# A change to a kernel

A Trainium2 kernel in raw Bass. Each change is traced through the code before it is run; then its result is given, and at the end why.

## The inputs

The reference program's inputs, by name, type and shape:

~~~text
x: float32 [1, 1024, 128]
ctx_768: float32 [1, 6404, 96]
L0_xattn_Wq: float32 [128, 128]
L0_xattn_bq: float32 [128]
L0_xattn_Wk: float32 [96, 128]
L0_xattn_bk: float32 [128]
L0_xattn_Wv: float32 [96, 128]
L0_xattn_bv: float32 [128]
L0_ffn_Wg: float32 [8, 128]
L0_ffn_ln_scale: float32 [8, 128]
L0_ffn_ln_bias: float32 [8, 128]
L0_ffn_W1: float32 [8, 128, 32]
L0_ffn_b1: float32 [8, 32]
L0_ffn_W2: float32 [8, 32, 128]
L0_ffn_b2: float32 [8, 128]
L1_xattn_Wq: float32 [128, 512]
L1_xattn_Wk: float32 [96, 512]
L1_xattn_Wv: float32 [96, 512]
L1_xattn_Wo: float32 [512, 128]
L1_xattn_bo: float32 [128]
L1_ffn_gw: float32 [128, 32]
L1_ffn_gb: float32 [32]
L1_ffn_w1: float32 [32, 128, 64]
L1_ffn_b1: float32 [32, 64]
L1_ffn_w3: float32 [32, 128, 64]
L1_ffn_b3: float32 [32, 64]
L1_ffn_w2: float32 [32, 64, 128]
L1_ffn_b2: float32 [32, 128]
L1_ffn_sw1: float32 [128, 128]
L1_ffn_sb1: float32 [128]
L1_ffn_sw3: float32 [128, 128]
L1_ffn_sb3: float32 [128]
L1_ffn_sw2: float32 [128, 128]
L1_ffn_sb2: float32 [128]
~~~

## The kernel

This version passes the check below. Parts that the changes do not touch are left out, as marked.

~~~python
from contextlib import ExitStack
import concourse.bass as bass
from concourse import mybir
F32 = mybir.dt.float32
F32R = mybir.dt.float32r
BF16 = mybir.dt.bfloat16
U32 = mybir.dt.uint32
ALU = mybir.AluOpType
ACT = mybir.ActivationFunctionType
AX = mybir.AxisListType.X
P = 128
TOK = 1024
# ... lines 13 to 16 left out
CD = 96
KT = 126
TILES = 51
# ... lines 20 to 25 left out
HEADS = 8
HD = 64
# ... lines 28 to 47 left out
FIRST_PAIRS, FIRST_KP = ((0, 1), (2, 3), (6, 7)), 4
GT = 4
GROUPS_H = -(-TILES // GT)
STEPS = TT // 2
TWO_STEPS = GROUPS_H // 2 * STEPS
FIRST_STEPS = TWO_STEPS + STEPS
KEYS_AT = (3, 6, 8, 10, 13, 15, 18, 20, 22, 24)
QUERIES_FIRST = (16, 21)
LOWEST = -3.0e38
EARLY = (3, 3, 5)
# ... lines 58 to 66 left out
RING = 16
AHEAD = RING - 1
PROBS = 2 * GT
LAST_ROWS = KEYS - (TILES - 1) * KT
def group_tiles(c):
    return min(GT, TILES - c * GT)
def rows_of(t):
    return LAST_ROWS if t == TILES - 1 else KT
def block_tiles(b):
    return range(b * GT, b * GT + group_tiles(b))
def projected_in(h, b):
    group = GROUPS_H * h + b + AHEAD
    return group if group < GROUPS_H * HEADS else None
def group_parts(g):
    n = group_tiles(g % GROUPS_H)
# ... lines 82 to 90 left out
def key_bank(g):
    return FIRST_KP + g % 2 if g < EARLY[0] else FIRST_KP
def steps_in(h, b):
    group = GROUPS_H * h + b + AHEAD - 1
    if group >= GROUPS_H * HEADS:
        return [], [], []
    steps = [group * STEPS + i for i in range(STEPS)]
    middle = [GROUPS_H * STEPS + b] if h == 0 and b < STEPS else []
# ... lines 99 to 103 left out
def by_vector(h, t):
    return h == HEADS - 1 or t % GT == GT - 1
def vector_done(h, t):
    before = h * (TILES // GT)
    return before + (max(t, 1) if h == HEADS - 1 else (t + 1) // GT)
def vector_adds(h, t):
    before = h * (TILES // GT)
    return before + (max(t, 1) if h == HEADS - 1 else t // GT + 1)
def build_program(nc, x, ctx_rows, ctx_t, a_wq, a_bq, a_wkt, a_bk, a_wv, a_bv,
# ... lines 113 to 116 left out
    with ExitStack() as ctx:
# ... lines 118 to 126 left out
        ps = ctx.enter_context(nc.psum_tensor("ps", [P, 8, HALF], F32))
# ... lines 128 to 154 left out
        wv1_f = v_mem[0:CD, 2 * TOK:2 * TOK + HEADS * HD]
# ... lines 156 to 159 left out
        in_x, in_a, in_wv, in_f0, in_c, in_f1 = (sem(f"in_{n}") for n in ("x", "a", "wv", "f0", "c", "f1"))
# ... lines 161 to 169 left out
        a_q, a_qsb, a_qhi, a_qlo, a_rows, a_chi, a_clo, a_wvs, a_qcopy, a_acczero, a_o, a_out, a_rsum, a_x = (
# ... lines 171 to 178 left out
        ring_rows = sem("ring_rows")
        c_qproj, c_qhi, c_qlo, c_qlow, c_kp, c_khi, c_kfull = (
            sem(f"c_{n}") for n in ("qproj", "qhi", "qlo", "qlow", "kp", "khi", "kfull"))
        a_ones = sem("a_ones")
        c_klo_first, c_klo = sem("c_klo_first"), sem("c_klo")
# ... lines 184 to 210 left out
        pmax, pmin, qmax, qmin, keep = (over_ctx(TT, GROUPS) for _ in range(5))
        x3_t = over_ctx(TOK)
        with ExitStack() as first:
# ... lines 214 to 223 left out
            wv1_hi = sb_a("wv1_hi", [P, HEADS * HD], F32R)
# ... lines 225 to 254 left out
        rows_hi, rows_lo = (w[0:KT, 0:CH * P].rearrange("p (j c) -> p j c", j=CH)[:, :, 0:CD + 1] for w in (wv1_hi, wv1_lo))
        with ExitStack() as second:
            def sb_b(name, shape, dt=F32):
                return second.enter_context(nc.sbuf_tensor(name, shape, dt))
            ring = sb_b("ring", [P, RING, GT, 2, KT], F32R)
# ... lines 260 to 263 left out
            chunk_max = sb_b("chunk_max", [P, 2, TT, GROUPS_H])
# ... lines 265 to 289 left out
        def f32(ap):
            return ap.bitcast(F32)
# ... lines 292 to 295 left out
        def context_lo(eng, first, end, done):
            part = slice(first, end)
            eng.wait_ge(a_chi, (end - 1) // CHUNKS + 1)
            eng.tensor_tensor(keys_hl[0:CD, part, 1, :], ctx_f.rearrange("p (n k) -> p n k", k=KT)[:, part, :],
                              f32(keys_hl[0:CD, part, 0, :]), ALU.subtract).then_inc(done, 1)
# ... lines 301 to 305 left out
        def _(sp):
# ... lines 307 to 311 left out
            for q in range(CH):
                part = slice(q * CHUNKS * KT, (q + 1) * CHUNKS * KT)
                sp.dma_start(ctx_f[:, part], ctx_t[:, part]).then_inc(in_ctx[q], 16)
                if q == 0:
                    sp.dma_start(wv1_f, c_wv_in).then_inc(in_wv, 16)
# ... lines 317 to 345 left out
            def next_weights(h):
                sp.wait_ge(c_qproj, 2 * (h - 1))
                sp.dma_start(wq1[:, h % 2, :], c_wq_in[h]).then_inc(c_wq[h % 2], 16)
                sp.wait_ge(c_kp, GROUPS_H * (h - 1))
# ... lines 350 to 383 left out
        def _(pool):
# ... lines 385 to 401 left out
            pool.wait_ge(ln_out, TT)
            context_lo(pool, 0, CLO_FIRST, a_clo)
            pool.wait_ge(a_wvs, 1)
            pool.wait_ge(a_clo, 1)
            pool.tensor_tensor(wv1_lo[0:CD, :], wv1_f, f32(wv1_hi[0:CD, :]), ALU.subtract).then_inc(a_wvs, 1)
            pool.wait_ge(a_wvs, 2)
            context_lo(pool, CLO_FIRST, CHUNKS, a_clo)
            for q in range(1, CH):
                pool.wait_ge(a_clo, q + 1)
                context_lo(pool, q * CHUNKS, (q + 1) * CHUNKS, a_clo)
            pool.wait_ge(a_clo, CH + 1)
            pool.wait_ge(a_qhi, 2)
            pool.tensor_copy(q_shift[0:CD, :], f32(q_max[0:CD, :])).then_inc(a_qcopy, 1)
            pool.wait_ge(a_qcopy, 1)
            pool.tensor_copy(q_pad[0:CD, :], f32(q_max[0:CD, :])).then_inc(a_qcopy, 1)
            pool.wait_ge(a_qcopy, 2)
            pool.wait_ge(a_qlo, 1)
            pool.tensor_tensor(q_all[0:CD, :], q_raw, f32(q_max[0:CD, :]), ALU.subtract).then_inc(a_qlo, 1)
            pool.memset(f32(keys_hl[CD:P, :, 1, :]), 0.0).then_inc(a_rows, 1)
            pool.wait_ge(a_rows, 6)
            pool.memset(f32(keys_hl[CD:CD + 1, TILES - 1, 1, PAD_AT:KT]), 1.0).then_inc(a_rows, 1)
            pool.wait_ge(a_qlo, 2)
            with pool.Fori(0, CHUNKS) as g:
                k1 = pool.snap(g + 1)
                for j in range(CH):
                    pool.wait_ge(a_rhi[j], k1)
                    pool.wait_ge(a_lo[(j - 1) % CH], k1 if j else g)
                    pool.tensor_tensor(rows_lo[:, j, :], vslot[:, j, 0:CD + 1], f32(rows_hi[:, j, :]),
                                       ALU.subtract).then_inc(a_lo[j], 1)
            pool.wait_ge(attended[CH - 1], CHUNKS)
            pool.memset(f32(q_low[0:HD, :, :]), 0.0).then_inc(ring_rows, 1)
# ... lines 433 to 439 stand in the diff
                    pool.tensor_tensor(x_tok[:, :, :], x_tok[:, :, :], bo1[:, :].unsqueeze(1).to_broadcast([P, TT, D]),
                                       ALU.add).then_inc(c_bo, 1)
                    pool.wait_ge(c_bo, 1)
                if g == AHEAD - 1:
                    pool.memset(f32(ring[0:HD, g:RING, :, 1, :]), 0.0).then_inc(ring_rows, 1)
                    pool.wait_ge(ring_rows, 2 * g + 2)
                    pool.memset(f32(ring[0:TT, g:RING, :, 1, :]), 1.0).then_inc(ring_rows, 1)
                else:
# ... lines 448 to 453 stand in the diff
                    pool.wait_ge(ln_out, 2 * TT)
                pool.tensor_tensor(ring[HD:P, g, 0:n, 1, :], k_full[:, g % 2, 0:n, :], f32(ring[HD:P, g, 0:n, 0, :]),
                                   ALU.subtract).then_inc(c_klo_first, 1)
            def normalize(h):
                pool.wait_ge(c_turn, 80 * h + 80)
                pool.wait_ge(c_acc, h + 1)
                pool.tensor_tensor(acc[:, h % BATCH, :], acc[:, h % BATCH, :], spread_sums[:, h % 2, :],
                                  ALU.mult).then_inc(c_rden, 1)
            def queries_lo(h, half):
                raw = spread_sums[half * HD:(half + 1) * HD, (h + 1) % 2, :]
                pool.wait_ge(c_kept, queries_kept(h))
                if half == 0:
                    pool.wait_ge(c_qhi, 2 * h + 2)
                    hi = q_heads[0:HD, h % 3, cols(half)]
                else:
                    pool.wait_ge(c_qlow, h + 1)
                    hi = q_low[HD:P, h % 3, cols(half)]
                pool.tensor_tensor(q_heads[HD:P, h % 3, cols(half)], raw, f32(hi), ALU.subtract).then_inc(c_qlo, 1)
            for h in range(HEADS):
                sums = psums[:, h % 2, :]
                for t in range(1, TILES):
                    if t == 4 * GT + 2 and h:
                        pool.wait_ge(c_sum, adds_to(h, t - 1))
                        normalize(h - 1)
                        pool.wait_ge(c_rden, 2 * h)
                    if t in (8 * GT, 10 * GT) and h + 2 < HEADS:
                        half = (t // GT - 8) // 2
                        pool.wait_ge(c_sum, adds_to(h, t - 1))
                        queries_lo(h + 2, half)
                        pool.wait_ge(c_qlo, 2 * (h + 2) + half + 1)
                    n, r = TILES * h + t, rows_of(t)
                    width = HALF if by_vector(h, t) else TOK
                    pool.wait_ge(c_exped, 2 * n + 2)
                    if t == 1:
                        if h >= 2:
                            pool.wait_ge(c_sums, h - 1)
                        if h == 0:
                            pool.wait_ge(c_klo_first, AHEAD)
# ... lines 492 to 498 left out
                    pool.wait_ge(c_sum, adds_to(h, TILES - 1))
                    pool.wait_ge(c_sumd, vector_done(h, TILES - 1))
                    pool.tensor_tensor(sums[:, HALF:TOK], sums[:, HALF:TOK], psums_v[:, h % 2, :], ALU.add).then_inc(c_sum, 1)
            pool.wait_ge(c_attended, TILES * HEADS)
            pool.wait_ge(c_sum, adds_to(HEADS - 1, TILES - 1))
            pool.memset(f32(spread1[2 * E1:3 * E1, :, :]), 0.0).then_inc(g_b2, 1)
            pool.wait_ge(g_b2, 2)
            pool.tensor_tensor(b2_parts[2 * E1:3 * E1, :], b2_1[:, :], f32(b2_parts[0:E1, :]), ALU.subtract).then_inc(g_b2, 1)
            pool.wait_ge(g_b2, 3)
            for m in range(PAIRS1):
                pool.wait_ge(g_whi, m + 1)
                pool.tensor_tensor(w_parts[:, m % W_SLOTS, 1, :], pair_w[:, m, 0:2 * P], f32(w_parts[:, m % W_SLOTS, 0, :]),
                                   ALU.subtract).then_inc(g_wlo, 1)
        @block.scalar
        def _(act):
            def std_of(n, twice=False):
                act.wait_ge(ln_var, n + 1)
                if twice:
                    act.activation(std[:, :], mean_var[:, :, 1], ACT.Sqrt, bias=eps2_col[:, :],
                                   scale=1.0 + EPS).then_inc(ln_std, 1)
                else:
                    act.activation(std[:, :], mean_var[:, :, 1], ACT.Sqrt, bias=eps_col[:, :]).then_inc(ln_std, 1)
            def turned(n, dst):
                act.wait_ge(tr_psum, 2 * n + 1)
                act.copy(dst[:, 0:HALF], ps[:, 6, :]).then_inc(tr_act, 1)
            act.wait_ge(consts, 4)
            act.activation(first_std[:, :], zero_col[:, :], ACT.Sqrt, bias=eps_col[:, :])
            std_of(0)
            turned(0, xn_t)
            def context_hi(q):
                part = slice(q * CHUNKS, (q + 1) * CHUNKS)
                act.wait_ge(in_ctx[q], 16)
# ... lines 531 to 541 stand in the diff
                act.wait_ge(a_vproj[j], g + 1)
                if g:
                    act.wait_ge(a_vout[j], 16 * g)
                act.copy(v_stage[:, j, :], ps[0:KT, 4 + j, :]).then_inc(a_vevac[j], 1)
                if n in (1, 5):
                    context_hi(n // 4 + 1)
            act.activation(first_std[:, :], zero_col[:, :], ACT.Exp)
            def exp0(jj, kv, kp):
                act.wait_ge(a_padd[jj], kp)
                act.wait_ge(a_plo0[jj], kp)
                for half in range(2):
                    u = 2 * jj + half
                    act.wait_ge(scored[u], kv)
                    act.activation(probs0[:, jj, cols(half)], ps[0:KT, u, :], ACT.Exp, scale=float(D) ** -0.5)
            def exp0_hi(jj, kv, kp):
                for half in range(2):
                    u = 2 * jj + half
                    act.wait_ge((a_av0, attended)[half][(jj - 1) % CH], kv if jj else kp)
                    act.activation(p_hi[:, cols(half)], ps[0:KT, u, :], ACT.Exp,
                                   scale=float(D) ** -0.5).then_inc(exped[u], 1)
            def exp_tiles(k, k1, k2):
                exp0(1, k1, k)
                exp0_hi(0, k1, k)
                exp0(2, k1, k)
                exp0_hi(1, k1, k)
                if k2 is not None:
                    exp0(0, k2, k1)
                exp0_hi(2, k1, k)
            exp0(0, 1, 0)
            with act.Fori(0, CHUNKS - 1) as g:
                exp_tiles(g, act.snap(g + 1), act.snap(g + 2))
# ... lines 573 to 583 stand in the diff
                         ps[HD:P, key_bank(g), 0:n * KT].rearrange("p (n k) -> p n k", k=KT)).then_inc(c_kfull, 1)
            act.wait_ge(in_f0, 16 * 9)
            act.copy(spread0_r[:, :, :], spread0[:, :, :]).then_inc(f_w, 1)
            for j in range(CH):
                act.wait_ge(a_vout[j], 16 * CHUNKS)
            k_first(0)
            std_of(1, twice=True)
            for g in range(1, EARLY[0]):
                k_first(g)
            turned(1, xn_t)
            for g in range(EARLY[0], EARLY[1]):
                k_first(g)
            act.wait_ge(f_biassb, 1)
            for n in range(2 * G0):
                g, half = n // 2, n % 2
                if n == 2:
                    act.wait_ge(f_pe, PE_MASK)
                    for part in range(2):
                        ins = act.copy(mask_r[:, cols(part)], ps[0:E0, B_MASK[part], :])
                    ins.then_inc(f_masktsb, 1)
                act.wait_ge(f_pe, PE_HIDDEN[n])
                act.activation(hid0[:, g, cols(half)], ps[:, B_HIDDEN[n], :], ACT.Gelu, bias=hb0[:, g:g + 1]).then_inc(f_gelu, 1)
            for g in range(EARLY[1], EARLY[2] - 1):
                k_first(g)
            std_of(2)
            k_first(EARLY[2] - 1)
            turned(2, xn_t)
            def q_hi(h, half, bank):
                act.wait_ge(c_qproj, 2 * h + half + 1)
                act.copy(q_heads[:, h % 3, cols(half)], ps[:, bank, :]).then_inc(c_qhi, 1)
            def q_rows(h):
                act.wait_ge(c_qhi, 2 * h + 2)
                act.copy(q_low[HD:P, h % 3, :], f32(q_heads[0:HD, h % 3, :])).then_inc(c_qlow, 1)
            def k_hi_parts(g, bank):
                act.wait_ge(c_kp, g + 1)
                for part, tiles in group_parts(g):
                    for half in range(2):
                        ins = act.copy(ring[half * HD:(half + 1) * HD, g % RING, tiles, 0, :],
                                       ps[part * HD:(part + 1) * HD, bank, 0:(tiles.stop - tiles.start) * KT]
                                       .rearrange("p (n k) -> p n k", k=KT))
                ins.then_inc(c_khi, 1)
            def acc_out(h):
                act.wait_ge(c_attended, TILES * (h + 1))
                if h >= BATCH:
                    act.wait_ge(c_out, 1)
                act.copy(acc[:, h % BATCH, :], ps[:, B_ACC, :]).then_inc(c_acc, 1)
            def sums_out(h):
                act.wait_ge(c_sums, h + 1)
                act.copy(spread_sums[:, h % 2, :], ps[:, B_SUMS[h], :]).then_inc(c_kept, 1)
            def queries_out(h):
                act.wait_ge(c_qproj, 2 * h + 2)
                if h >= 3:
                    act.wait_ge(c_rden, 2 * (h - 2))
                act.copy(spread_sums[:, (h + 1) % 2, :], ps[:, B_QUERIES, :]).then_inc(c_kept, 1)
            def queries_hi(h, low):
                act.wait_ge(c_kept, queries_kept(h))
                for half in range(2):
                    dst = q_low[HD:P, h % 3, cols(half)] if low else q_heads[0:HD, h % 3, cols(half)]
                    ins = act.copy(dst, spread_sums[half * HD:(half + 1) * HD, (h + 1) % 2, :])
                    if not low:
                        ins.then_inc(c_qhi, 1)
                if low:
                    ins.then_inc(c_qlow, 1)
            for half in range(2):
                q_hi(0, half, FIRST_PAIRS[2][half])
            q_rows(0)
            for n in range(FIRST_STEPS):
                if n < TWO_STEPS:
                    first = FIRST_PAIRS[2 * n % 3][0]
                    act.wait_ge(c_max, 4 * n + 2)
                    if n >= 2:
# ... lines 655 to 661 stand in the diff
            act.activation(first_std[:, :], zero_col[:, :], ACT.Exp)
            def exps(h, t):
                n, r = TILES * h + t, rows_of(t)
                if t % GT == 0:
                    h0, t0 = divmod(n + len(block_tiles(t // GT)) - 1 - PROBS, TILES)
                    if h0 < 0:
                        act.wait_ge(c_klo_first, AHEAD)
                    else:
                        act.wait_ge(c_sum, adds_to(h0, t0))
                        if vector_done(h0, t0):
                            act.wait_ge(c_sumd, vector_done(h0, t0))
                for half in range(2):
                    u = 2 * n + half
                    act.wait_ge(c_scored, u + 1)
                    act.activation(probs[0:r, n % PROBS, cols(half)], ps[0:r, score_bank(t, half), :], ACT.Exp,
                                   scale=float(HD) ** -0.5).then_inc(c_exped, 1)
            for h in range(HEADS):
                for b in range(GROUPS_H):
                    if b == 0 and h:
                        acc_out(h - 1)
                    for t in block_tiles(b):
                        exps(h, t)
                    g = projected_in(h, b)
                    if g is not None:
                        k_hi_parts(g, B_KEYS)
                    if b == 1 and h:
                        sums_out(h - 1)
                    if b == QUERIES_AT and h + 2 < HEADS:
                        queries_out(h + 2)
                    if b in (QUERIES_AT + 1, QUERIES_AT + 2) and h + 2 < HEADS:
                        queries_hi(h + 2, b == QUERIES_AT + 2)
            acc_out(HEADS - 1)
            def w_hi(m):
# ... lines 695 to 697 left out
                act.copy(w_parts[:, m % W_SLOTS, 0, :], pair_w[:, m, 0:2 * P]).then_inc(g_whi, 1)
            act.wait_ge(in_f1, 16 * 5)
            act.copy(spread1[0:2 * E1, :, :], spread_raw[0:2 * E1, :, :])
            for part in range(2):
                ins = act.copy(b2_parts[part * E1:(part + 1) * E1, :], b2_1[:, :])
# ... lines 703 to 708 left out
            act.copy(x_hi[:, 0:HALF], ps[:, B_TURN, :]).then_inc(g_xhi, 1)
            act.wait_ge(tr_psum, 8)
            act.copy(xn_t[:, HALF:TOK], ps[:, B_TURN + 1, :]).then_inc(tr_act, 1)
            act.copy(x_hi[:, HALF:TOK], ps[:, B_TURN + 1, :]).then_inc(g_xhi, 1)
# ... lines 713 to 723 left out
            def gates_out(half):
                for part in (0, 2):
                    act.copy(cw_parts[part * E1:(part + 1) * E1, cols(half)],
                             ps[0:E1, B_CHOICE + half, :]).then_inc(g_cwtsb, 1)
            for k in range(ITEMS):
                silu_of(k)
                if k < AHEAD_UP:
                    act.copy(gate_way[:, k, :], ps[:, UP_BANKS[up_set(k)][1], :]).then_inc(g_out, 1)
# ... lines 732 to 738 left out
        def _(dve):
            def layernorm(n, src, dst):
# ... lines 741 to 753 left out
                for t in range(TT):
                    dve.tensor_scalar(dst[:, t, :], src[:, t, :], mean_var[:, t, 0:1], rstd[:, t:t + 1],
                                      ALU.subtract, ALU.mult).then_inc(ln_out, 1)
# ... lines 757 to 791 left out
            def probs_lo(j, k1):
                for half in range(2):
                    dve.wait_ge(exped[2 * j + half], k1)
                    dve.tensor_tensor(p_lo[:, cols(half)], probs0[:, j, cols(half)], f32(p_hi[:, cols(half)]),
                                      ALU.subtract).then_inc((a_plo0, a_padd)[half][j], 1)
# ... lines 797 to 863 left out
            def q_lo(h, half, bank):
                dve.wait_ge(c_qhi, 2 * h + half + 1)
                q = q_heads[HD:P, h % 3, cols(half)]
                dve.tensor_tensor(q, ps[HD:P, bank, :], f32(q), ALU.subtract).then_inc(c_qlo, 1)
            def k_lo(g, bank):
                dve.wait_ge(c_khi, g + 1)
                for part, tiles in group_parts(g):
                    rows = slice(part * HD, (part + 1) * HD)
                    ins = dve.tensor_tensor(ring[HD:P, g % RING, tiles, 1, :],
                                            ps[rows, bank, 0:(tiles.stop - tiles.start) * KT]
                                            .rearrange("p (n k) -> p n k", k=KT),
                                            f32(ring[rows, g % RING, tiles, 0, :]), ALU.subtract)
                ins.then_inc(c_klo, 1)
            def maxima(step, count, banks):
                g, i = step // STEPS, 2 * (step % STEPS)
                h, c = divmod(g, GROUPS_H)
                dve.wait_ge(c_max, 2 * count + 2)
                dve.tensor_reduce(chunk_max[:, h % 2, i:i + 2, c], ps[:, banks[0]:banks[1] + 1, 0:group_tiles(c) * KT], AX,
                                  ALU.max).then_inc(c_reduced, 1)
            def row_maxima(h, count):
                dve.wait_ge(c_reduced, count)
                groups = chunk_max[:, h % 2, :, :] if h else chunk_max[:, 0, :, 0:GROUPS_H:2]
# ... lines 886 to 907 left out
                for half in range(2):
                    tiles = slice(half * (TT // 2), (half + 1) * (TT // 2))
                    ins = dve.tensor_tensor(x_tok[:, tiles, :],
                                            ps[:, PAIRS[1][half], :].rearrange("p (t d) -> p t d", d=D),
                                            x_tok[:, tiles, :], ALU.add)
                ins.then_inc(c_x, 1)
            def add_last_output():
                dve.wait_ge(c_rden, 2 * HEADS - 1)
                for t in range(TT):
                    u, half = divmod(t, 2)
                    t = half * (TT // 2) + u
                    dve.wait_ge(c_out, 3 + u // 2)
                    ins = dve.scalar_tensor_tensor(out=x_tok[:, t, :], in0=ps[:, LAST_OUT[u // 2][half], tile_cols(u)],
                                                   scalar=rden[:, t:t + 1], in1=x_tok[:, t, :], op0=ALU.mult, op1=ALU.add)
                ins.then_inc(c_x, 1)
            def first_maxima(n):
                dve.wait_ge(c_max, 4 * n + 4 if n < TWO_STEPS else 2 * (n + TWO_STEPS) + 2)
                c, i = 2 * (n // STEPS), 2 * (n % STEPS)
                if n >= TWO_STEPS:
                    first = FIRST_PAIRS[(n + TWO_STEPS) % 3][0]
                    dve.tensor_reduce(chunk_max[:, 0, i:i + 2, c], ps[:, first:first + 2, 0:group_tiles(c) * KT], AX,
                                      ALU.max).then_inc(c_reduced, 1)
                else:
                    dve.wait_ge(c_over, n + 1)
                    for half in range(2):
                        extra = beyond[:, n % 2, half, :]
                        dve.tensor_tensor_reduce(out=extra, in0=ps[:, FIRST_PAIRS[(2 * n + 1) % 3][half], 0:GT * KT], in1=extra,
                                                 scale=1.0, scalar=LOWEST, op0=ALU.add, op1=ALU.max,
                                                 accum_out=chunk_max[:, 0, i + half, c:c + 1]).then_inc(c_reduced, 1)
            for half in range(2):
                dve.wait_ge(c_qhi, half + 1)
# ... lines 939 to 946 stand in the diff
            shift(0, B_AUX)
            def add_rows(h, t):
                n, r = TILES * h + t, rows_of(t)
                first = 1 if h == HEADS - 1 else GT - 1
                sums, new = psums_v[:, h % 2, :], probs[0:KT, n % PROBS, HALF:TOK]
                dve.wait_ge(c_exped, 2 * n + 2)
                if t > first:
                    dve.wait_ge(c_sumd, vector_adds(h, t) - 1)
                    dve.tensor_tensor(sums[0:r, :], sums[0:r, :], new[0:r, :], ALU.add).then_inc(c_sumd, 1)
                    return
                if h >= 2:
                    dve.wait_ge(c_sums, h - 1)
                if h < HEADS - 1:
                    dve.tensor_copy(sums, new).then_inc(c_sumd, 1)
                else:
                    dve.tensor_tensor(sums, probs[0:KT, (n - 1) % PROBS, HALF:TOK], new, ALU.add).then_inc(c_sumd, 1)
            count = GROUPS_H * STEPS
            for h in range(HEADS):
                for b in range(GROUPS_H):
                    before, middle, behind = steps_in(h, b)
                    for k, step in enumerate(before):
                        maxima(step, count + k, PAIRS[k])
                    if h == HEADS - 1:
                        for t in block_tiles(b)[:2]:
                            if t:
                                add_rows(h, t)
                    if (h, b) == (BATCH, BATCH_AT):
                        add_outputs(0)
                    if b == GROUPS_H - 1 and h + 1 < HEADS:
                        shift(h + 1, B_SHIFT)
                    count += len(before)
# ... lines 978 to 987 left out
                    if b == GROUPS_H - 2 and h + 1 < HEADS:
# ... lines 989 to 1003 left out
            for half in range(2):
                dve.wait_ge(g_xhi, half + 1)
                dve.tensor_tensor(x_lo[:, cols(half)], ps[:, B_TURN_V + half, :], f32(x_hi[:, cols(half)]),
                                  ALU.subtract).then_inc(g_xlo, 1)
# ... lines 1008 to 1019 left out
            dve.tensor_tensor(gp, gl, over(gm, TT, E1), ALU.subtract).then_inc(g_exp, 1)
# ... lines 1021 to 1044 left out
            link(dve.tensor_tensor(gp.rearrange("p t (g m) -> p t g m", m=E1 // GROUPS), members,
                                   over(keep, TT, GROUPS, E1 // GROUPS), ALU.subtract))
# ... lines 1047 to 1069 left out
            for half in range(2):
                dve.wait_ge(g_cwtsb, 2 * half + 2)
                dve.tensor_tensor(cw_parts[E1:2 * E1, cols(half)], ps[0:E1, B_CHOICE + half, :],
                                  f32(cw_parts[0:E1, cols(half)]), ALU.subtract).then_inc(g_spread_ready, 1)
            for k in range(2, 4):
                joined(k)
            for j in range(ITEMS - 2):
                weighted(j)
                if j + 4 < AHEAD_UP:
                    joined(j + 4)
                if j + AHEAD_UP < ITEMS:
                    joined(j + AHEAD_UP)
            for half in range(2):
                dve.wait_ge(g_y, ITEMS - 1 + half)
                dve.tensor_scalar(x3_t[:, cols(half)], ps[:, B_Y + half, :], sb2[:, :], None, ALU.add).then_inc(g_fin[half], 1)
        @block.tensor
        def _(pe):
            def turn(n, src, layernorm=None):
                for t in range(TT):
                    if layernorm is not None:
                        pe.wait_ge(ln_out, layernorm * TT + t + 1)
                    ins = pe.transpose(ps[:, 6 + t // 4, tile_cols(t % 4)], src[:, t, :], ident[:, :])
                    if t % 4 == 3:
                        ins.then_inc(tr_psum, 1)
            def idle(n, bank, width=P):
                for _ in range(n):
                    pe.matmul(ps[:, bank, 0:width], ident[:, :], ident[:, 0:width], start=True, stop=True)
            def turn_idling(n, src, layernorm, bank):
                for t in range(TT):
                    pe.wait_ge(ln_out, layernorm * TT + t + 1)
                    ins = pe.transpose(ps[:, 6 + t // 4, tile_cols(t % 4)], src[:, t, :], ident[:, :])
                    if t % 4 == 3:
                        ins.then_inc(tr_psum, 1)
                    if t < TT - 1:
                        idle(1, bank, HD)
            def turned(n):
# ... lines 1106 to 1112 stand in the diff
            pe.wait_ge(in_a, 16 * 6)
            for half in range(2):
                pe.wait_ge((tr_act, tr_dve)[half], 1)
                pe.matmul(ps[:, 3 + half, :], wq0[:, :], xn_t[:, cols(half)], start=True, stop=True).then_inc(a_q, 1)
            for half in range(2):
                pe.wait_ge(a_qsb, half + 1)
                pe.matmul(ps[0:CD + 1, 6 + half, :], wkt0[:, :], q0_t[:, cols(half)], start=True, stop=True).then_inc(a_q, 1)
            def values0(n):
                g, j = divmod(n, CH)
                if n == 0:
                    pe.wait_ge(a_wvs, 2)
                if n in (0, CLO_FIRST, CHUNKS, 2 * CHUNKS):
                    pe.wait_ge(a_clo, (0, CLO_FIRST, CHUNKS, 2 * CHUNKS).index(n) + 1)
                if n == CH - 1:
                    pe.wait_ge(a_qlo, 1)
                if g:
                    pe.wait_ge(a_vevac[j], g)
                v = ps[0:KT, 4 + j, :]
                pe.matmul(v, keys_hl[0:CD, n, 0, :], wv1_hi[0:CD, :], start=True, stop=False)
                pe.matmul(v, keys_hl[0:CD, n, 0, :], wv1_lo[0:CD, :], start=False, stop=False)
                pe.matmul(v, keys_hl[0:CD, n, 1, :], wv1_hi[0:CD, :], start=False, stop=True).then_inc(a_vproj[j], 1)
            pe.wait_ge(a_ones, 2)
            pe.wait_ge(a_rows, 1)
            for g in range(CHUNKS):
                for i in range(TT):
                    if g == 0 and i % (TT // 2) == 0:
                        pe.wait_ge(a_qhi, 2 * i // TT + 1)
                    if i == 0:
                        pe.wait_ge(a_chi, (g * CH + CH - 1) // CHUNKS + 1)
                    pair = (TT * g + i) // 2
                    if i % 2 == 0 and pair >= 2:
# ... lines 1144 to 1149 stand in the diff
                values0(n)
            pe.wait_ge(c_found, 1)
            pe.wait_ge(a_vevac[0], CHUNKS)
            for t in range(TT):
                ins = pe.matmul(ps[CD:CD + 1, B_MAX + t // 4, tile_cols(t % 4)], row_max[:, t:t + 1], neg_ident[:, :],
                                start=True, stop=True)
            ins.then_inc(c_row, 1)
            values0(TILES - 1)
            def scores0(jj, kv, kp, first=False):
                pe.wait_ge(slot_keys[jj], kv)
                for half in range(2):
                    u = 2 * jj + half
                    if first:
                        pe.wait_ge(shifted, half + 1)
                    pe.wait_ge(exped[u], kp)
                    s = ps[0:KT, u, :]
                    pe.matmul(s, kslot[0:CD + 1, jj, 0, :], q_shift[0:CD + 1, cols(half)], start=True, stop=False)
                    pe.matmul(s, kslot[0:CD, jj, 0, :], q_all[0:CD, cols(half)], start=False, stop=False)
                    pe.matmul(s, kslot[0:CD + 1, jj, 1, :], q_pad[0:CD + 1, cols(half)], start=False,
                              stop=True).then_inc(scored[u], 1)
            def attend0(j, k1):
                pe.wait_ge(a_lo[j], k1)
                for half in range(2):
                    o = ps[0:CD + 1, 6 + half, :]
                    pe.wait_ge((a_plo0, a_padd)[half][j], k1)
                    pe.matmul(o, rows_hi[:, j, :], p_hi[:, cols(half)], start=False, stop=False, skip_group_check=True)
                    pe.matmul(o, rows_lo[:, j, :], p_hi[:, cols(half)], start=False, stop=False, skip_group_check=True)
                    pe.matmul(o, rows_hi[:, j, :], p_lo[:, cols(half)], start=False, stop=False,
                              skip_group_check=True).then_inc((a_av0, attended)[half][j], 1)
            pe.wait_ge(a_qlo, 2)
            def chunk0(k, k1, k2):
                scores0(2, k1, k)
                attend0(0, k1)
                if k2 is not None:
                    scores0(0, k2, k1)
                attend0(1, k1)
                if k2 is not None:
                    scores0(1, k2, k1)
                attend0(2, k1)
            scores0(0, 1, 0, first=True)
            scores0(1, 1, 0)
            pe.wait_ge(a_vevac[CH - 1], CHUNKS)
            pe.wait_ge(a_acczero, 1)
            with pe.Fori(0, CHUNKS - 1) as g:
                chunk0(g, pe.snap(g + 1), pe.snap(g + 2))
            chunk0(CHUNKS - 1, CHUNKS, None)
            pe.wait_ge(a_o, 2)
            for t in range(TT):
                ins = pe.matmul(ps[:, t % 4, (t // 4) * 256:(t // 4) * 256 + D + 1], o0[:, tile_cols(t)], wv0[:, :],
                                start=True, stop=True)
            ins.then_inc(a_out, 1)
            def k_proj(g):
                h, c = divmod(g, GROUPS_H)
                if c == 0:
# ... lines 1204 to 1210 stand in the diff
                at, width = c * GT * KT, group_tiles(c) * KT
                pe.matmul(ps[:, key_bank(g), 0:width], wk1[:, h % 2, :], ctx_f[:, at:at + width], start=True,
                          stop=True).then_inc(c_kp, 1)
            pe.wait_ge(f_w, 3)
            pe.wait_ge(consts, 1)
            for g in range(G0):
                ins = pe.matmul(ps[:, B_AUX, g:g + 1], w1b[:, tile_cols(g)], ones[:, 0:1], start=True, stop=True)
            ins.then_inc(f_pe, 1)
            for g in range(EARLY[0]):
                k_proj(g)
            pe.wait_ge(a_x, 1)
            idle(5, B_HIDDEN[2])
            turn_idling(1, xn, 1, B_HIDDEN[2])
            idle(3, B_HIDDEN[2])
            turned(1)
            pe.wait_ge(in_f0, 16 * 9)
            for t in range(TT):
                ins = pe.matmul(ps[:, B_LOGITS, t * E0:(t + 1) * E0], xn_t[:, tile_cols(t)], wgt, start=True, stop=True)
            ins.then_inc(f_pe, 1)
            def hidden(n):
                g, half = n // 2, n % 2
                pe.matmul(ps[:, B_HIDDEN[n], :], w1s[:, tile_cols(g)], xn_t[:, cols(half)], start=True, stop=True).then_inc(f_pe, 1)
            for n in range(2):
                hidden(n)
            for g in range(EARLY[0], EARLY[1]):
                k_proj(g)
            pe.wait_ge(f_step, 5)
            for t in range(TT):
                ins = pe.transpose(ps[0:E0, B_MASK[t // 4], tile_cols(t % 4)], mask0[:, t, :], ident[:, :])
            ins.then_inc(f_pe, 1)
            for n in range(2, 2 * G0):
# ... lines 1242 to 1259 left out
            for g in range(EARLY[1], EARLY[2]):
                k_proj(g)
            idle(4, B_HIDDEN[2])
            turn_idling(2, xn, 2, B_HIDDEN[2])
            idle(3, B_HIDDEN[2])
# ... lines 1265 to 1275 left out
            def k_proj_parts(g, bank):
                h, c = divmod(g, GROUPS_H)
# ... lines 1278 to 1284 left out
            def max_scores(step, banks):
                g, i = step // STEPS, 2 * (step % STEPS)
                h, c = divmod(g, GROUPS_H)
                pe.wait_ge(c_khi, g + 1)
                pe.wait_ge(c_qhi, 2 * h + 2)
                pe.wait_ge(c_qlow, h + 1)
                for half, q in enumerate((q_heads, q_low)):
                    rows = slice(half * HD, (half + 1) * HD)
                    pe.matmul(ps[:, banks[half], 0:group_tiles(c) * KT], q[rows, h % 3, tile_cols(i + half)],
                              ring[rows, g % RING, 0:group_tiles(c), 0, :], start=True, stop=True).then_inc(c_max, 1)
# ... lines 1295 to 1297 left out
            def scores1(h, t, half, reduced):
                n, r = TILES * h + t, rows_of(t)
                g, j = GROUPS_H * h + t // GT, t % GT
                if j == 0 and half == 0:
                    pe.wait_ge(c_khi, g + 1)
                    if g < AHEAD:
                        pe.wait_ge(c_klo_first, g + 1)
                    else:
                        pe.wait_ge(c_klo, g - AHEAD + 1)
# ... lines 1307 to 1315 left out
                elif n >= GT:
# ... lines 1317 to 1323 left out
                if j == 1 and half == 0 and g >= 1:
                    pe.wait_ge(c_klo, min(g, GROUPS_H * HEADS - AHEAD))
                s = ps[0:r, k % BANKS_S, :]
                pe.matmul(s, ring[:, g % RING, j, 0, 0:r], q_heads[:, h % 3, cols(half)], start=True, stop=False)
                pe.matmul(s, ring[:, g % RING, j, 1, 0:r], q_low[:, h % 3, cols(half)], start=False,
# ... lines 1329 to 1371 left out
            pe.wait_ge(ring_rows, 1)
            pe.wait_ge(c_qhi, 2)
            pe.wait_ge(c_qlow, 1)
            def first_products(c, i, banks, q_rows, start, stop):
                pe.wait_ge(c_khi, c + 1)
                for half, q in enumerate(q_rows):
                    rows = slice(half * HD, (half + 1) * HD)
                    ins = pe.matmul(ps[:, banks[half], 0:group_tiles(c) * KT], q[rows, tile_cols(i + half)],
                                    ring[rows, c % RING, 0:group_tiles(c), 0, :], start=start, stop=stop)
                    if stop:
                        ins.then_inc(c_max, 1)
            first_q = q_heads[:, 0, :], q_low[:, 0, :]
            for n in range(FIRST_STEPS):
                c, i = 2 * (n // STEPS), 2 * (n % STEPS)
                if n < TWO_STEPS:
                    banks = FIRST_PAIRS[2 * n % 3]
                    if n == 1:
                        pe.wait_ge(c_qlo, 2)
                    if n >= 2:
                        pe.wait_ge(c_reduced, 2 * n - 2)
                    first_products(c, i, banks, first_q, True, False)
                    if n < 2 * STEPS:
                        pe.wait_ge(c_neg, 1 + i // STEPS)
                    first_products(c + 1, i, banks, (q_neg, q_neg), False, True)
                    if n:
                        pe.wait_ge(c_over, n)
                    first_products(c + 1, i, FIRST_PAIRS[(2 * n + 1) % 3], first_q, True, True)
                else:
                    if n == TWO_STEPS + 1:
                        pe.wait_ge(c_over, TWO_STEPS)
                    else:
                        pe.wait_ge(c_reduced, 2 * TWO_STEPS + {0: -2, 2: 0, 3: 1}[n - TWO_STEPS])
                    first_products(c, i, FIRST_PAIRS[(n + TWO_STEPS) % 3], first_q, True, True)
                if n in KEYS_AT:
                    k_proj(EARLY[2] + KEYS_AT.index(n))
                if n in QUERIES_FIRST:
                    half = QUERIES_FIRST.index(n)
# ... lines 1409 to 1418 stand in the diff
                    before, middle, behind = steps_in(h, b)
                    for k, step in enumerate(before):
                        pe.wait_ge(c_reduced, count + k - 1)
                        if k and h == 0 and b == 0:
                            pe.wait_ge(c_shift, 2)
                        max_scores(step, PAIRS[k])
                    reduced = count + len(before)
                    count = reduced
                    for t in block_tiles(b):
                        for half in range(2):
                            scores1(h, t, half, reduced - len(before) // 2)
                            if b == GROUPS_H - 1 and t % GT == 2 and half == 0 and h + 1 < HEADS:
                                pe.wait_ge(c_exped, 2 * (TILES * h + b * GT) + B_SHIFT + 1)
                                row_shift(h + 1, B_SHIFT)
                        if t % GT == 2:
                            if before:
                                pe.wait_ge(c_reduced, reduced)
                            for step in middle:
                                max_scores(step, PAIRS[1])
                                count += 1
                            if (h, b) == (BATCH, BATCH_AT):
                                pe.wait_ge(c_rden, 2 * BATCH)
                                for done in range(BATCH):
                                    ins = project_out(done, PAIRS[1], done == 0, done == BATCH - 1)
                                ins.then_inc(c_out, 1)
                    for k, step in enumerate(behind):
                        if k == 0:
                            pe.wait_ge(c_exped, 2 * (TILES * h + b * GT) + BANKS_S)
                        elif middle:
                            pe.wait_ge(c_reduced, count)
                        elif (h, b) == (BATCH, BATCH_AT):
                            pe.wait_ge(c_x, 1)
# ... lines 1451 to 1472 left out
            def warm(n, bank, width=2 * D):
                for _ in range(n):
# ... lines 1475 to 1620 left out
~~~

## The check

Each version is built for the chip and then run in the instruction-level simulator with its race detector on. The run must end, and the outputs must be finite and agree with the reference within bounds. A version can fail by a data race, a semaphore race, a deadlock, NaN or inf, wrong values, a read of memory that it has not written, or a refusal by the build. The simulator fills memory that was never written with NaN and refuses most reads of bytes that still belong to an earlier tile. The race detector takes semaphore waits and drains, with what follows from them, as order. Queue order serves between TensorE's matmuls and transposes, except in the row-tile case below; on another engine it does not order a compute instruction's write after an earlier compute instruction's read, whatever the distance. It also counts as data races, when nothing orders them, two engines on one PSUM bank and 32-partition quadrant, reads included; two matmuls from different row tiles of one tiling mode into one bank and quadrant; and two Pool instructions in which different Q7 cores both read or both write the same 16 partitions, the cores being counted from each operand's start partition. A wait on an engine's compute instruction covers its earlier compute instructions. Most reads of SBUF or PSUM bytes last written under another tensor's name are refused, padding included.

## Change 1, to the kernel above

~~~diff
--- before.py
+++ after.py
@@ -433,7 +433,9 @@
             for g in range(AHEAD):
                 n = group_tiles(g % GROUPS_H)
                 if g:
-                    pool.wait_ge(c_klo_first, g)
+                    pool.wait_ge(ring_rows, 2 * g + 1)
+                    if g <= EARLY[-1]:
+                        pool.wait_ge(c_klo_first, g)
                 if g == EARLY[-1]:
                     pool.wait_ge(ln_out, 3 * TT)
                     pool.wait_ge(in_c, 48)
@@ -448,6 +450,8 @@
                     pool.memset(f32(ring[0:HD, g, :, 1, :]), 0.0).then_inc(ring_rows, 1)
                     pool.wait_ge(ring_rows, 2 * g + 2)
                     pool.memset(f32(ring[0:TT, g, :, 1, :]), 1.0).then_inc(ring_rows, 1)
+                if g >= EARLY[-1]:
+                    continue
                 pool.wait_ge(ring_rows, 2 * g + 3)
                 pool.wait_ge(c_kfull, g + 1)
                 if g == 1:
@@ -531,11 +535,11 @@
                 act.copy(keys_hl[0:CD, part, 0, :],
                          ctx_f.rearrange("p (n k) -> p n k", k=KT)[:, part, :]).then_inc(a_chi, 1)
             context_hi(0)
+            act.wait_ge(in_wv, 16)
+            act.copy(wv1_hi[0:CD, :], wv1_f).then_inc(a_wvs, 1)
             for half in range(2):
                 act.wait_ge(a_q, 3 + half)
                 act.copy(q_max[0:CD + 1, cols(half)], ps[0:CD + 1, 6 + half, :]).then_inc(a_qhi, 1)
-            act.wait_ge(in_wv, 16)
-            act.copy(wv1_hi[0:CD, :], wv1_f).then_inc(a_wvs, 1)
             act.copy(halves(q_raw), ps[0:CD, 6:8, :]).then_inc(a_qlo, 1)
             for n in range(TILES):
                 g, j = divmod(n, CH)
@@ -573,11 +577,13 @@
             exp_tiles(CHUNKS - 1, CHUNKS, None)
             act.wait_ge(attended[CH - 1], CHUNKS)
             act.copy(o0[:, 0:HALF], ps[0:CD + 1, 6, :]).then_inc(a_o, 1)
-            def k_first(g):
+            def k_first(g, by_vector=False):
                 n = group_tiles(g % GROUPS_H)
                 act.wait_ge(c_kp, g + 1)
                 act.copy(ring[:, g, 0:n, 0, :],
                          ps[:, key_bank(g), 0:n * KT].rearrange("p (n k) -> p n k", k=KT)).then_inc(c_khi, 1)
+                if by_vector:
+                    return
                 if g >= 2:
                     act.wait_ge(c_klo_first, g - 1)
                 act.copy(k_full[:, g % 2, 0:n, :],
@@ -655,7 +661,7 @@
                         act.wait_ge(c_reduced, 2 * n - 2)
                     act.activation(beyond[:, n % 2], ps[:, first:first + 2, 0:GT * KT], ACT.Relu).then_inc(c_over, 1)
                 if n in KEYS_AT:
-                    k_first(EARLY[2] + KEYS_AT.index(n))
+                    k_first(EARLY[2] + KEYS_AT.index(n), by_vector=True)
                 if n in QUERIES_FIRST:
                     q_hi(1, QUERIES_FIRST.index(n), B_AUX)
             q_rows(1)
@@ -939,8 +945,17 @@
                 dve.tensor_scalar(q_neg[:, cols(half)], ps[:, FIRST_PAIRS[2][half], :], -1.0, None, ALU.mult).then_inc(c_neg, 1)
             for half in range(2):
                 q_lo(0, half, FIRST_PAIRS[2][half])
+            def k_lo_early(g):
+                n = group_tiles(g % GROUPS_H)
+                dve.wait_ge(c_khi, g + 1)
+                if g == EARLY[-1]:
+                    dve.wait_ge(ring_rows, 2 * g + 2)
+                dve.tensor_tensor(ring[HD:P, g, 0:n, 1, :], ps[HD:P, key_bank(g), 0:n * KT].rearrange("p (n k) -> p n k", k=KT),
+                                  f32(ring[HD:P, g, 0:n, 0, :]), ALU.subtract).then_inc(c_klo_first, 1)
             for n in range(FIRST_STEPS):
                 first_maxima(n)
+                if n in KEYS_AT:
+                    k_lo_early(EARLY[2] + KEYS_AT.index(n))
                 if n in QUERIES_FIRST:
                     q_lo(1, QUERIES_FIRST.index(n), B_AUX)
             row_maxima(0, GROUPS_H * STEPS)
@@ -1106,7 +1121,7 @@
                 pe.wait_ge(tr_act, n + 1)
                 pe.wait_ge(tr_dve, n + 1)
             pe.wait_ge(consts, 1)
-            for _ in range(30):
+            for _ in range(19):
                 pe.matmul(ps[:, 5, 0:P], ones[:, :], ones[:, :], start=True, stop=True)
             pe.wait_ge(in_id, 16)
             turn_idling(0, xn, 0, 5)
@@ -1144,6 +1159,8 @@
                         pe.wait_ge(max_reduced, pair - 1)
                     pe.matmul(ps[:, i % 4, 0:CK], q_max[0:CD + 1, tile_cols(i)],
                               keys_hl[0:CD + 1, g * CH:g * CH + CH, 0, :], start=True, stop=True).then_inc(max_scored, 1)
+                    if g == 0 and i in (1, 3, 5):
+                        idle(3, 5)
                     if g and i in (1, 3, 5):
                         values0((g - 1) * CH + i // 2)
             for n in (TILES - 3, TILES - 2):
@@ -1204,7 +1221,9 @@
                     pe.wait_ge(c_wk[h % 2], 16 * (h // 2 + 1))
                 if g == 1:
                     pe.wait_ge(f_biassb, 1)
-                if g >= 1 and key_bank(g) == key_bank(g - 1):
+                if g > EARLY[-1]:
+                    pe.wait_ge(c_klo_first, g)
+                elif g >= 1 and key_bank(g) == key_bank(g - 1):
                     pe.wait_ge(c_kfull, g)
                 elif g >= 2:
                     pe.wait_ge(c_kfull, g - 1)
@@ -1409,10 +1428,12 @@
                     if half:
                         pe.wait_ge(c_qlo, 3)
                     q_proj(1, half, B_AUX)
+            idle(8, FIRST_KP)
             pe.wait_ge(c_qlo, 4)
             pe.wait_ge(ring_rows, 2 * AHEAD + 1)
             row_shift(0, B_AUX)
-            pe.wait_ge(c_kfull, AHEAD)
+            pe.wait_ge(c_klo_first, AHEAD)
+            idle(3, FIRST_KP)
             count = GROUPS_H * STEPS
             for h in range(HEADS):
                 for b in range(GROUPS_H):
~~~

### Trace

1. Hunks in order.
 - Pool first-key loop: waits `ring_rows` 2g+1 when g>0, and `c_klo_first` g only for g<=5.
 - Pool: `continue` for g>=`EARLY[-1]`=5, so the low-part subtract for g=5..14 leaves Pool.
 - Act: the `wv1_hi` copy and its `in_wv` wait move ahead of the `q_max` copies.
 - Act `k_first(..., by_vector)`: no `k_full` copy and no `c_kfull` for g=5..14.
 - Act loop: passes `by_vector=True` at the KEYS_AT steps.
 - DVE: new `k_lo_early(g)` reads `ps[HD:P, 4]`, writes `ring[HD:P, g, 0:n, 1, :]`, increments `c_klo_first`.
 - PE: 30 opening matmuls become 19. `idle(3, 5)` is added at g==0, i in 1, 3, 5.
 - PE `k_proj`: g>5 waits `c_klo_first` g.
 - PE after the first-step loop: `idle(8, FIRST_KP)` is added, the wait `c_kfull` 15 becomes `c_klo_first` 15, and `idle(3, FIRST_KP)` follows.

2. Pool counts. `q_low` memset makes `ring_rows` 1. Each g adds two. g=0 ends at 3, and g=1 waits 3. g=5 waits 11, reaches 12 and then 13. g=14 waits 29, takes the `AHEAD - 1` branch, waits 30 and ends at 31. PE's `ring_rows, 2 * AHEAD + 1` is 31, so it is met. Memsets are on partitions 0..63 and 0..7. The zeroing is completed by the wait 2g+2 before the ones are written.

3. Can two engines increment `c_klo_first` in an unordered way? Pool gives 1..5 (g=0..4). At g=5 Pool waits `c_klo_first` 5 before the memset that makes `ring_rows` 12. DVE at g==5 waits `ring_rows, 2 * g + 2` = 12 before giving 6. So 6 follows 5, and later values come from DVE alone. Closed by that DVE wait.

4. Do early Pool memsets of slots 6..14 hit live bytes? They now follow `c_klo_first` 5 and `ln_out` 24, both far past the first attention. Slot writes there are to partitions 0..63 of index 1; DVE writes HD:P. Act writes index 0. Disjoint. The exact placement of the older tensors is in left-out lines.

5. New DVE operands: one PSUM input and one SBUF input, output in SBUF; the one-PSUM-input rule of the Trainium skill's PSUM page holds. `ring[HD:P, g, 0:n, 0, :]` is written by Act, and `c_khi` g+1 covers it. Both start at partition 64.

6. Bank 4 during the loop. `k_proj(5)` at n=3: `key_bank(5)`==`key_bank(4)`=4, waits `c_kfull` 5, still given by `k_first(4)`. `k_proj(6)` at n=6 waits `c_klo_first` 6: DVE's subtract at its n=3, itself after `c_khi` 6, so both readers of bank 4 are finished. Middle trip: `k_proj(9)` at n=13 waits 9, given by DVE at n=10. Last: `k_proj(14)` at n=24 waits 14, given at n=22.

7. Can this hang? DVE at n=3 needs `c_khi` 6, from Act at n=3 after `c_kp` 6 from PE at n=3. Pool needs nothing from DVE's new work after `c_klo_first` 5. `first_products` at n=8 needs `c_khi` 6, already given around n=3. No cycle appears.

8. Moved `wv1_hi` copy. Sync issues `wv1_f` right after the first context part, before the others; `in_wv` 16 is waited on by Act before the copy. `a_wvs` is 1 from Act, then 2 from Pool after waiting 1. Nothing that feeds this DMA waits for `a_qhi` in the printed lines. Closed.

9. `idle(3, 5)` at g==0: `values0` first writes bank 5 (j=1) at g=1, so the first reader, Act's `a_vproj[1]` copy, comes after. The scores of pairs use banks 0..3, `a_q` products 3, 4, 6, 7. The earlier idling in bank 5 has no printed reader. No conflict is seen. Cutting 30 to 19 matmuls removes no wait.

10. `idle(8, FIRST_KP)`: each writes `ps[:, 4, 0:128]`, all four quadrants, `start=True`. Who read bank 4 last? KEYS_AT[9]=24 gives g=14, with `key_bank(14)`=4. Act's `k_first(14)` copies `ps[:, 4, 0:504]` at its n=24, and DVE's `k_lo_early(14)` reads `ps[HD:P, 4, 0:504]` after `first_maxima(24)`. Which PE wait after `k_proj(14)` orders those reads before the idle matmuls?

11. PE waits from there, by hand:
 - n=25: `c_over` 24, from Act's activation at n=23, before `k_first(14)`.
 - n=26: `c_reduced` 48, the second half of `first_maxima(23)`.
 - n=27: `c_reduced` 48+1=49.
 - `first_products` at c=12 waits `c_khi` 13, while the copy of g=14 gives 15.
 `c_reduced` counts: 24 steps times 2 = 48, `first_maxima(24)` gives 49, and 27 gives 52, which agrees with `GROUPS_H * STEPS`=52. So 49 is the instruction before `k_lo_early(14)` on DVE; it does not cover it. `first_maxima(24)` waits `c_max` 98, PE's products, and nothing about Act's copy.

12. Is another wait hidden between? The diff context shows the loop ending with `q_proj(1, half, B_AUX)`, run at n=16 and 21 only, and then directly `idle(8, FIRST_KP)`. `pe.wait_ge(c_qlo, 4)`, the `ring_rows` wait and `pe.wait_ge(c_klo_first, AHEAD)` all come afterwards. Only the last would cover the two reads (DVE's increment 15 follows `c_khi` 15). Hence Act's read and DVE's read of bank 4, columns 0..127, are unordered against PE's eight writes. The PSUM page also treats one bank and quadrant shared by two engines as a collision.

13. The later `idle(3, FIRST_KP)` follows `c_klo_first` 15, so its bank is free. `row_shift(0, B_AUX)` keeps its prior waits.

14. Weighing: build operands look legal, counters and the mixed semaphore close, and no cycle was found. The first fault is the idle write on bank 4 without a wait for g=14's readers. It is a missing order in the program itself, so the detector should report it on any schedule. If the copies are late, the keys of g=14 would also be corrupted, but the race report is expected first. Forecast: data race on PSUM bank 4.

Verdict before the run: it fails with a data race (chance of passing: 5 in 100).

### Result

The version failed with a data race.

~~~text
PsumBankConflict: PSUM bank conflict (core 0): PE WRITE(ps) and the earlier Activation READ(ps) both use PSUM bank 4, partitions 0-31, and nothing orders them: the earlier instruction is Activation instruction #327 and engine PE is only synchronized with Activation instructions through #326.
Prior Instruction I-2163 : ACT TensorCopy wait:S[c_kp]>=15 out=[dt.float32r@ring_set+14112:[[16128, 128], [252, 4], [1, 126]]] in=[dt.float32@ps_set+2048:[[4096, 128], [1, 504]]]  update:S[c_khi]++1
Current Instruction I-8099 :  PE Matmult out=[dt.float32@ps_set+2048:[[4096, 128], [1, 128]]] in=[dt.float32@ident_set:[[128, 128], [1, 128]], dt.float32@ident_set:[[128, 128], [1, 128]]] start_tensor_calc=True stop_tensor_calc=True tile_size=(128, 128) tile_position=(0, 0) 
~~~

## Trying a fix

Steps 10 to 12 found this: I-2163, Activation #327 with `c_kp` 15, is the `k_first(14)` copy; I-8099 is `idle(8, FIRST_KP)`. Through #326 matches `c_over` 24. The existing `c_klo_first` 15 wait covers both bank 4 readers, so it belongs before that idling.

~~~diff
--- before.py
+++ after.py
@@ -1429,9 +1429,9 @@
                         pe.wait_ge(c_qlo, 3)
                     q_proj(1, half, B_AUX)
+            pe.wait_ge(c_klo_first, AHEAD)
             idle(8, FIRST_KP)
             pe.wait_ge(c_qlo, 4)
             pe.wait_ge(ring_rows, 2 * AHEAD + 1)
             row_shift(0, B_AUX)
-            pe.wait_ge(c_klo_first, AHEAD)
             idle(3, FIRST_KP)
             count = GROUPS_H * STEPS
~~~

DVE gives `c_klo_first` 15 with its own read of bank 4, after `c_khi` 15 from Act's copy, so one wait orders all eight writes. Its inputs, `c_kp` 15 and the products of n=24, precede the wait on PE, so no cycle arises, and no count changes. The remaining risk is a second fault hidden behind the first, likely in the early Pool memsets or DVE ring writes over older tensors placed in left-out lines. Chance of passing: 82 in 100.

The patched version passed the check.

The pass confirms that bank 4's readers are now ordered before `idle(8, FIRST_KP)` and the check found no second fault, which the forecast feared, behind the first; the patched version was not run on a chip. The patch cures the fault. It gives up the overlap of the eight idle matmuls with the last reads of bank 4. Both idles stay, and the moved wait still covers the later `idle(3, FIRST_KP)`.

## Why change 1 failed

The deciding rule is in the message and on the Trainium skill's PSUM page: two engines on one bank and quadrant need an order, reads included. Before the change no idle matmuls stood there, and `pe.wait_ge(c_kfull, AHEAD)` came before the main loop. The page says the hardware neither arbitrates nor stalls, and that colliding reads return mostly wrong data, so a chip is exposed too.

The trace in hindsight. Steps 10 to 12 decided it, by naming bank 4's last readers and counting every later PE wait against them. The message names only the Act pair; the DVE pair in step 12 is equally unordered by the code, but no run shows it. One sentence of step 7 is false: Pool does need DVE's new work after `c_klo_first` 5, since its sum loop at h=0, t=1 waits `pool.wait_ge(c_klo_first, AHEAD)`, and DVE now gives 6 to 15. That closes no cycle, because in the printed lines nothing that DVE needs from Pool for those increments comes after `ring_rows` 12, so the step's conclusion stands. The pass of the patched version supports steps 2, 3, 6, 8 and 9 and step 7's finding of no cycle under the checker, since it keeps those `ring_rows` and `c_klo_first` counts, the moved `wv1_hi` copy and the `idle(3, 5)` calls. Step 4 rested partly on left-out lines about older tensors, and the same pass raised no objection there.

To carry over. When dummy warm-up matmuls are added on a PSUM bank, list the other engines' last reads and writes of that bank in the quadrants that the dummies write, and check that a PE wait covering each stands before the first dummy write, since a wait just after it does not help.
